# A change to a kernel

A Trainium2 kernel in raw Bass. Each change is traced through the code before it is run; then its result is given, and at the end why.

## The inputs

From the reference program:

~~~python
kernel_name = 'mk_flamingo_gated_d2_seqx_r4_f5c8e8'
~~~

The reference program's inputs, by name, type and shape:

~~~text
x: float32 [4, 512, 256]
ctx_1024: float32 [4, 512, 256]
mask_BxS2_bk1: bool [4, 512]
mask_SxS2_fk1: float32 [512, 512]
g_xattn: float32 [2]
g_ffn: float32 [2]
L0_xattn_relative_bias: float32 [1, 16, 512, 512]
L0_xattn_Wq: float32 [256, 256]
L0_xattn_bq: float32 [256]
L0_xattn_Wk: float32 [256, 256]
L0_xattn_bk: float32 [256]
L0_xattn_Wv: float32 [256, 256]
L0_xattn_bv: float32 [256]
L0_xattn_Wo: float32 [256, 256]
L0_xattn_bo: float32 [256]
L0_ffn_Wp1: float32 [256, 128]
L0_ffn_bp1: float32 [128]
L0_ffn_Wp2: float32 [128, 8]
L0_ffn_bp2: float32 [8]
L0_ffn_W1: float32 [8, 256, 512]
L0_ffn_b1: float32 [8, 512]
L0_ffn_W2: float32 [8, 512, 256]
L0_ffn_b2: float32 [8, 256]
L0_ffn_Wo: float32 [256, 256]
L0_ffn_bo: float32 [256]
L1_xattn_Wq: float32 [256, 256]
L1_xattn_bq: float32 [256]
L1_xattn_Wk: float32 [256, 256]
L1_xattn_bk: float32 [256]
L1_xattn_Wv: float32 [256, 256]
L1_xattn_bv: float32 [256]
L1_xattn_Wo: float32 [256, 256]
L1_xattn_bo: float32 [256]
L1_ffn_gate_w: float32 [8, 256]
L1_ffn_experts_gate_up: float32 [8, 704, 256]
L1_ffn_experts_down: float32 [8, 256, 352]
L1_ffn_shared_gate_w: float32 [704, 256]
L1_ffn_shared_up_w: float32 [704, 256]
L1_ffn_shared_down_w: float32 [256, 704]
L1_ffn_shared_expert_gate_w: float32 [1, 256]
~~~

## The kernel

This version passes the check below. Parts that the changes do not touch are left out, as marked.

~~~python
from contextlib import ExitStack
import concourse.bass as bass
from concourse import mybir
ALU = mybir.AluOpType
ACT = mybir.ActivationFunctionType
F32 = mybir.dt.float32
# ... lines 7 to 12 stand in the diff
N = B * S
DC = D // P
TT = N // P
QT = S // P
E0, F0, NAV = 8, 512, 128
E1, I1, SI = 8, 352, 704
# ... lines 19 to 22 left out
NEG = -1.0e30
MASK_C = -1000000000.0
# ... lines 25 to 30 stand in the diff
    stats_done, mv_done, var_ready = sem(tag + "stats_done"), sem(tag + "mv_done"), sem(tag + "var_ready")
    std_ready, rstd_ready = sem(tag + "std_ready"), sem(tag + "rstd_ready")
# ... lines 33 to 35 left out
    with nc.Block() as block:
        @block.vector
        def _(dve):
# ... lines 39 to 46 left out
            nc.vector.tensor_scalar(sb.rstd[:, :], sb.mv[:, :, 1], EPS, None, ALU.add).then_inc(var_ready, 1)
# ... lines 48 to 58 left out
        def _(act):
            act.wait_ge(var_ready, 1)
            nc.scalar.activation(sb.std[:, :], sb.rstd[:, :], ACT.Sqrt).then_inc(std_ready, 1)
            for g in range(G):
                act.wait_ge(turned, 2 * g + 2)
                nc.scalar.activation(sb.xT[:, 1, g * S:(g + 1) * S], sb.ps[:, (2 * g + 1) % 8, :],
                                     ACT.Copy).then_inc(copied_act, 1)
# ... lines 66 to 135 left out
        def _(pool):
            for n in range(NT):
                pool.wait_ge(mid_done, n + 1)
                nc.gpsimd.tensor_tensor(sb.parts[:, n % 2, 2, :], sb.rest[:, n % 2, :], sb.parts[:, n % 2, 1, :],
                                        ALU.subtract).then_inc(low_done, 1)
        @block.sync
        def _(sp):
            for n in range(NT):
                which, mo, b = place(n)
                sp.wait_ge(low_done, n + 1)
                sp.dma_start(dram.qk[which, :, mo * P:(mo + 1) * P, b * S:(b + 1) * S].rearrange("s p t -> p s t"),
                             sb.parts[:, n % 2, :, :]).then_inc(stored[n % 2], 16)
            for i in range(2):
                sp.wait_ge(stored[i], 16 * (NT // 2))
def attention_phase(nc, sem, sb, at, dram, bias_dram, tag):
    per_head_bias = bias_dram is not None
    K = KS + 1 if per_head_bias else KS
    LOADS = 2 * len(Q_PARTS) + (1 if per_head_bias else 0)
# ... lines 154 to 157 left out
    exp_done = sem(tag + "exp_done")
# ... lines 159 to 165 left out
    out_done = sem(tag + "out_done")
# ... lines 167 to 175 left out
    def before(hg, b):
        return (hg, b - 1) if b else (hg - 1, B - 1)
    def slot(b, j):
# ... lines 179 to 202 left out
            def body(hg, first, last):
                for b in range(1, B):
                    load_qk(hg, b)
                if not last:
                    load_qk(hg + 1, 0)
                    for j in range(HG if per_head_bias else 0):
                        sp.wait_ge(biased, hg * 64 + 4 * (M - HG + j) + 4 + 2)
                        load_bias(hg + 1, j)
# ... lines 211 to 367 left out
        def _(pool):
            pool.nop().then_inc(turned, 8)
            pool.nop().then_inc(av_done, 2)
            pool.nop().then_inc(out_turned, 1)
            def body(hg, first, last):
                for b in range(B):
                    pool.wait_ge(av_done, hg * B + b + 1)
                    src = sb.v[:, b * QT:(b + 1) * QT, :].rearrange("p t (g f) -> p g t f", g=GROUPS)
                    nc.gpsimd.tensor_copy(
                        at.vq[:, b % 2, :, :, 0:DH],
                        src[:, bass.ds(hg, 1), :, :].rearrange("p g t (j d) -> p (g t) j d", j=HG)).then_inc(v_ready, 1)
            groups(pool, body)
def output_phase(nc, sem, sb, w, tag):
    turned, copied, copied_act = sem(tag + "turned"), sem(tag + "copied"), sem(tag + "copied_act")
    bias_added, proj_done, added = sem(tag + "bias_added"), sem(tag + "proj_done"), sem(tag + "added")
    G = TT // 4
    with nc.Block() as block:
# ... lines 385 to 408 left out
        def _(act):
            for g in range(G):
                act.wait_ge(turned, 2 * g + 2)
                nc.scalar.activation(sb.xT[:, 1, g * S:(g + 1) * S], sb.ps[:, 2 * (g % 2) + 1, :],
                                     ACT.Copy).then_inc(copied_act, 1)
        @block.gpsimd
        def _(pool):
            for v in range(TT // 2):
                nc.gpsimd.tensor_tensor(sb.x[:, 2 * v:2 * v + 2, :], sb.x[:, 2 * v:2 * v + 2, :],
                                        w.bo[:, :].unsqueeze(1).to_broadcast([P, 2, D]),
                                        ALU.add).then_inc(bias_added, 1)
        @block.vector
        def _(dve):
# ... lines 422 to 424 left out
            for v in range(TT // 2):
                dve.wait_ge(bias_added, v + 1)
                dve.wait_ge(proj_done, v + 1)
                xs = sb.x[:, 2 * v:2 * v + 2, :].rearrange("p a d -> p (a d)")
                nc.vector.scalar_tensor_tensor(xs, sb.ps[:, 4 + v % 4, :], w.gate, xs,
                                               ALU.mult, ALU.add).then_inc(added, 1)
def routed_ffn_phase(nc, sem, sb, f, args, tag):
    r1_done, r1_kept, r2_done = sem(tag + "r1_done"), sem(tag + "r1_kept"), sem(tag + "r2_done")
    logits_kept, top_done, idx_done = sem(tag + "logits_kept"), sem(tag + "top_done"), sem(tag + "idx_done")
    loaded = [sem(tag + f"loaded{i}") for i in range(2)]
    up_done, gelu_done, down_done = sem(tag + "up_done"), sem(tag + "gelu_done"), sem(tag + "down_done")
    down_kept, out_done, added = sem(tag + "down_kept"), sem(tag + "out_done"), sem(tag + "added")
    hid_added = sem(tag + "hid_added")
    FC = F0 // P
    with nc.Block() as block:
# ... lines 440 to 493 left out
        def _(dve):
# ... lines 495 to 500 left out
            for b in range(B):
# ... lines 502 to 507 left out
                for v in range(2):
# ... lines 509 to 511 left out
                    xs = sb.x[:, t:t + 2, :].rearrange("p a d -> p (a d)")
# ... lines 513 to 515 left out
        def _(pool):
            for v in range(TT // 2):
                xs, hs = sb.x[:, 2 * v:2 * v + 2, :], f.gh[:, v % 2, :, :]
# ... lines 519 to 522 left out
                nc.gpsimd.tensor_scalar(hs, sb.tok[:, 2 * v:2 * v + 2, :], f.gate, None, ALU.mult).then_inc(f.scaled, 1)
                pool.wait_ge(f.scaled, v + 1)
                pool.wait_ge(hid_added, 2 * v + 1)
                nc.gpsimd.tensor_tensor(xs, xs, hs, ALU.add).then_inc(hid_added, 1)
        @block.sync
        def _(sp):
            sp.wait_ge(idx_done, 1)
            for b in range(B):
                e = sp.value_load(f.idx[b:b + 1, 0:1], min_val=0, max_val=E0 - 1)
                if b >= 2:
                    sp.wait_ge(down_done, DC * (b - 1))
                    sp.wait_ge(down_kept, DC * (b - 1))
                s = loaded[b % 2]
                sp.dma_start(f.w1[:, b % 2, :, :], args["L0_ffn_W1"][bass.ds(e, 1), :, :].rearrange(
                    "e (c p) f -> (e p) c f", p=P)).then_inc(s, 16)
                sp.dma_start(f.w2[:, b % 2, :, :], args["L0_ffn_W2"][bass.ds(e, 1), :, :].rearrange(
                    "e (c p) f -> (e p) c f", p=P)).then_inc(s, 16)
                sp.dma_start(f.b1[:, b % 2, :], args["L0_ffn_b1"][bass.ds(e, 1), :, :].rearrange(
# ... lines 541 to 706 stand in the diff
    ctx = ExitStack()
    with ctx:
        names = [0]
        layer_sems, used = [ctx.enter_context(ExitStack())], []
        def sem(name):
            used.append(layer_sems[0].enter_context(nc.semaphore(name)))
            return used[-1]
# ... lines 714 to 718 left out
        def dram(name, shape, dt):
            return nc.dram_tensor(name, shape, dt, kind="Internal").ap()
        sb, buf = Names(), buffers(ctx)
        sb.x = buf("x", [P, TT, D], F32)
        sb.tok = buf("tok", [P, TT, D], F32)
        sb.xT = buf("xT", [P, DC, N], F32)
        sb.ident = buf("ident", [P, P], F32)
        sb.stats = buf("stats", [P, TT, 6], F32)
        sb.mv = buf("mv", [P, TT, 2], F32)
        sb.std = buf("std", [P, TT], F32)
        sb.rstd = buf("rstd", [P, TT], F32)
# ... lines 730 to 740 stand in the diff
            with ExitStack() as mem:
                aw, buf = Names(), buffers(mem)
                aw.o = buf("o", [P, DC, D], F32)
                aw.bo = buf("bo", [P, D], F32)
                sb.v = buf("v", [P, TT, D], F32)
                with ExitStack() as pm:
# ... lines 747 to 758 left out
                    loads_phase(nc, sem, sb, aw, a, layer, x_loaded, scratch, t)
                    layernorm_phase(nc, sem, sb, x_loaded if layer == 0 else None, f"n{layer}_")
                    s2 = Names()
                    s2.qk = scratch.qk[layer]
                    projection_phase(nc, sem, sb, aw, s2, f"p{layer}_")
                with ExitStack() as am:
# ... lines 765 to 769 left out
                    p01 = buf("p", [P, 2, QT, S], F32)
                    t.p = [p01[:, i, :, :] for i in range(2)] + [
                        sb.xT[:, i, :].rearrange("p (t k) -> p t k", t=QT) for i in range(2)]
                    t.pT = buf("pT", [P, HG + 2, QT, S], F32)
                    t.vq = buf("vq", [P, 2, QT, HG, VW], F32)
                    t.oT = buf("oT", [P, S], F32)
                    t.nmax = buf("nmax", [P, 4, QT], F32)
# ... lines 777 to 782 stand in the diff
            with ExitStack() as fm:
                if layer == 0:
# ... lines 785 to 802 left out
                    f.gate, f.gate03, f.scaled = sb.gates[:, 2:3], sb.gate03[:, 0:1], sem("hid_scaled")
# ... lines 804 to 806 left out
                    with nc.Block() as block:
                        @block.sync
                        def _(sp):
                            for s in used:
                                sp.sem_clear(s)
                    layer_sems[0].close()
                    layer_sems[0] = ctx.enter_context(ExitStack())
# ... lines 814 to 833 stand in the diff
                        def _(sp):
# ... lines 835 to 847 stand in the diff
    mask_kept, mask_stored = sem(L + "mask_kept"), sem(L + "mask_stored")
    consts = sem(L + "consts")
    with nc.Block() as block:
        @block.sync
        def _(sp):
            n = 0
            if layer == 0:
                sp.dma_start(sb.rawg[:, 0:2], a["g_xattn"].partition_broadcast(P)).then_inc(loaded, 16)
                sp.dma_start(sb.rawg[:, 2:4], a["g_ffn"].partition_broadcast(P)).then_inc(loaded, 16)
                sp.dma_start(t.m8[:, :], a["keymask"]).then_inc(loaded, 16)
# ... lines 858 to 861 left out
            for dst, src in ((w.qk[:, 0, :, :], a[L + "Wq"]), (w.qk[:, 1, :, :], a[L + "Wk"]),
                             (w.v[:, :, :], a[L + "Wv"]), (w.o[:, :, :], a[L + "Wo"])):
                sp.dma_start(dst, src.rearrange("(c p) n -> p c n", p=P)).then_inc(loaded, 16)
            sp.dma_start(w.bqk[:, 0, :], a[L + "bq"]).then_inc(loaded, 16)
# ... lines 866 to 877 left out
        def _(dve):
            dve.wait_ge(ready, 1)
            nc.vector.tensor_scalar(w.bqk[:, 0, :], w.bqk[:, 0, :], SCALE, None, ALU.mult)
            if layer == 0:
                nc.vector.tensor_scalar(t.mf[:, :], t.m8[:, :].bitcast(U8), 1.0, -NEG, ALU.subtract, ALU.mult).then_inc(mask_kept, 1)
# ... lines 883 to 891 left out
        def _(act):
            if layer == 0:
                act.wait_ge(ready, 1)
                nc.scalar.activation(sb.gates[:, :], sb.rawg[:, :], ACT.Tanh).then_inc(ready2, 1)
        @block.gpsimd
        def _(pool):
            if layer == 0:
                nc.gpsimd.memset(sb.ident[:, :], 0.0).then_inc(consts, 1)
# ... lines 900 to 907 stand in the diff
        @block.gpsimd
        def _(pool):
            nc.gpsimd.memset(at.vq[:, :, :, :, :], 0.0).then_inc(cleared, 1)
            pool.wait_ge(cleared, 1)
            nc.gpsimd.memset(at.vq[:, :, :, :, DH:DH + 1], 1.0).then_inc(cleared, 1)
            if layer == 0:
                pool.wait_ge(cleared, 2)
                nc.gpsimd.memset(at.qs[KS:KS + 1, :, :, :], 1.0)
        if layer == 1:
            @block.sync
            def _(sp):
                sp.dma_start(at.bias[:, 0, :, :], a["mask"].rearrange("(t p) k -> p t k", p=P)).then_inc(loaded, 16)
            @block.vector
            def _(dve):
                dve.wait_ge(loaded, 16)
                nc.vector.tensor_scalar(at.bias[:, 0, :, :], at.bias[:, 0, :, :], MASK_C, None, ALU.mult)
def routed_loads(nc, sem, sb, f, a):
    loaded, ready = sem("rl_loaded"), sem("rl_ready")
# ... lines 926 to 937 left out
        def _(dve):
            dve.wait_ge(ready, 1)
            nc.vector.tensor_scalar(f.bo[:, :], f.bo[:, :], sb.gate03[:, 0:1], None, ALU.mult)
def kernel(**inputs):
# ... lines 942 to 946 left out
    gate, up = i["L1_ffn_shared_gate_w"], i["L1_ffn_shared_up_w"]
    down = i["L1_ffn_shared_down_w"]
    gate_up = _np.concatenate([i["L1_ffn_experts_gate_up"]] + [
# ... lines 950 to 973 left out
    arrays, args = {}, {}
    for name, v in laid.items():
        v = _np.ascontiguousarray(v)
        arrays[f"in_{name}"] = v
        args[name] = nc.dram_tensor(f"in_{name}", v.shape, _mybir.dt.from_np(v.dtype), kind="ExternalInput").ap()
# ... lines 979 to 982 left out
~~~

## The check

Each version is built for the chip and then run in the instruction-level simulator with its race detector on. The run must end, and the outputs must be finite and agree with the reference within bounds. A version can fail by a data race, a semaphore race, a deadlock, NaN or inf, wrong values, a read of memory that it has not written, or a refusal by the build. The simulator fills memory that was never written with NaN and refuses most reads of bytes that still belong to an earlier tile.

## Change 1, to the kernel above

~~~diff
--- before.py
+++ after.py
@@ -7,6 +7,7 @@
 BF16 = mybir.dt.bfloat16
 U32 = mybir.dt.uint32
 U8 = mybir.dt.uint8
+I32 = mybir.dt.int32
 P = 128
 B, S, D = 4, 512, 256
 H, DH = 16, 16
@@ -25,6 +26,7 @@
 Q_PARTS = [0, 1, 2, 0, 1, 0]
 K_PARTS = [0, 0, 0, 1, 1, 2]
 KS = DH * len(Q_PARTS)
+SLOT_TILES = -(-(2 * TT + E1 - 1) // 4) * 4
 def chunks(n):
     return [(a, min(P, n - a)) for a in range(0, n, P)]
 def layernorm_phase(nc, sem, sb, x_loaded, tag):
@@ -541,166 +543,390 @@
                     "e p c -> (e p) c")).then_inc(s, 16)
                 sp.dma_start(f.b2[:, b % 2, :], args["L0_ffn_b2"][bass.ds(e, 1), :, :].rearrange(
                     "e p c -> (e p) c")).then_inc(s, 16)
-def gating_phase(nc, sem, sb, m, tag):
-    logits_done, top_done, idx_done, idxf_done = (sem(tag + n) for n in ("logits_done", "top_done", "idx_done", "idxf_done"))
-    exp_done, chain, shared_done = sem(tag + "exp_done"), sem(tag + "chain"), sem(tag + "shared_done")
-    E = E1
+def mixture_phase(nc, sem, sb, m, args, scr, zeroed, out):
+    E, IC, ST = E1, chunks(I1), SLOT_TILES
+    UP = B * len(IC)
+    logits_done, logits_kept, exp_done = sem("logits_done"), sem("logits_kept"), sem("scores_exp")
+    shared_gate, hot_ready, ranks_done = sem("shared_gate"), sem("hot_ready"), sem("ranks_done")
+    slots_ready, scattered = sem("slots_ready"), sem("scattered")
+    chain = sem("route_chain")
+    half_loaded = [sem(f"half_loaded{i}") for i in range(2)]
+    experts_loaded = sem("experts_loaded")
+    s_up, s_silu, s_prod = sem("shared_up"), sem("shared_silu"), sem("shared_prod")
+    s_down, x_added = sem("shared_down"), sem("x_added")
+    padded = sem("padded")
+    xg_loaded = [sem(f"xg_loaded{i}") for i in range(4)]
+    x_turned = sem("x_turned")
+    xT_kept = sem("xT_kept")
+    up_done = sem("up_done")
+    silu_done = sem("silu_done")
+    prod_done = sem("prod_done")
+    h_turned = sem("h_turned")
+    hT_kept = sem("hT_kept")
+    down_done = sem("down_done")
+    y_kept = sem("y_kept")
+    y_stored = [sem(f"y_stored{i}") for i in range(4)]
+    y_gathered = [sem(f"y_gathered{i}") for i in range(4)]
+    y_added = sem("y_added")
+    out_done = sem("out_done")
+    def shared_tile(half, b, i):
+        return half * UP + b * len(IC) + i
+    def tiles(eng, body):
+        body(0, True, False)
+        with eng.Fori(1, ST // 4 - 1) as it:
+            body(it, False, False)
+        body(ST // 4 - 1, False, True)
     with nc.Block() as block:
+        @block.sync
+        def _(sp):
+            for u in range(4):
+                sp.nop().then_inc(y_stored[u], 16)
+            for half in range(2):
+                sp.dma_start(m.sgu[:, half, :, :], args["gate_up"][E + half].rearrange("(c p) f -> p c f", p=P)
+                             ).then_inc(half_loaded[half], 16)
+                for i, (a, n) in enumerate(IC):
+                    sp.dma_start(m.sdn[0:n, half, i, :], args["down"][E + half, a:a + n, :]
+                                 ).then_inc(half_loaded[half], 16)
+            for e in range(E):
+                sp.dma_start(m.gu[:, e, :, :], args["gate_up"][e].rearrange("(c p) f -> p c f", p=P)
+                             ).then_inc(experts_loaded, 16)
+            for i, (a, n) in enumerate(IC):
+                sp.dma_start(m.dn[0:n, :, i, :], args["down"][0:E, a:a + n, :].rearrange("e p f -> p e f")
+                             ).then_inc(experts_loaded, 16)
+            sp.wait_ge(scattered, 16 * 2 * TT)
+            def slot_tile(buf, it, u):
+                return buf.rearrange("(i u p) d -> i u p d", u=4, p=P)[
+                    bass.ds(it, 1), u, :, :].rearrange("i p d -> (i p) d")
+            def store(it, u):
+                sp.wait_ge(y_kept, it * 4 + (u + 1 + 2))
+                sp.dma_start(slot_tile(scr.ys, it, u), m.y[:, u, :]).then_inc(y_stored[u], 16)
+            def body(it, first, last):
+                for u in range(4):
+                    sp.wait_ge(x_turned, it * 4 + (u + 1))
+                    sp.dma_start(m.xg[:, u, :], slot_tile(scr.xs, it, u)).then_inc(xg_loaded[u], 16)
+                    if not first:
+                        store(it - 1, u)
+                for u in range(4 if last else 0):
+                    store(it, u)
+            tiles(sp, body)
+            for b in range(B):
+                sp.wait_ge(y_added, 2 * QT * (b + 1))
+                sp.dma_start(out[b].rearrange("(t p) d -> p t d", p=P), sb.x[:, b * QT:(b + 1) * QT, :]
+                             ).then_inc(out_done, 16)
+            sp.wait_ge(out_done, 16 * B)
+        @block.gpsimd
+        def _(pool):
+            nc.gpsimd.memset(m.tri[:, 0, :], 1.0).then_inc(padded, 1)
+            pool.wait_ge(padded, 1)
+            nc.gpsimd.memset(m.tri[:, 1, :], 1.0).then_inc(padded, 1)
+            pool.wait_ge(padded, 2)
+            nc.gpsimd.affine_select(out=m.tri[:, 0, :], in_=m.tri[:, 0, :], compare_op=ALU.is_gt, fill=0.0,
+                                    base=0, pattern=[[1, P]], channel_multiplier=-1).then_inc(padded, 1)
+            pool.wait_ge(padded, 3)
+            nc.gpsimd.iota(m.count_i[:, :], pattern=[[1, ST]], base=0, channel_multiplier=0).then_inc(padded, 1)
+            pool.wait_ge(padded, 4)
+            nc.gpsimd.tensor_copy(m.count[:, :], m.count_i[:, :]).then_inc(padded, 1)
+            pool.wait_ge(padded, 5)
+            nc.gpsimd.memset(m.hs[:, :, I1:len(IC) * P], 0.0).then_inc(padded, 1)
+            pool.nop().then_inc(x_turned, 4)
+            pool.wait_ge(zeroed, 16)
+            pool.wait_ge(slots_ready, 1)
+            for t in range(TT):
+                for c in range(2):
+                    pool.indirect_dma_start(
+                        out=scr.xs, out_offset=bass.IndirectOffsetOnAxis(ap=m.slot[:, c, t:t + 1], axis=0),
+                        in_=sb.tok[:, t, :], in_offset=None).then_inc(scattered, 16)
+            for u in range(4):
+                pool.wait_ge(y_stored[u], 16 * (ST // 4 + 1))
+            for t in range(TT):
+                for c in range(2):
+                    n = 2 * t + c
+                    if n >= 4:
+                        pool.wait_ge(y_added, n - 3)
+                    pool.indirect_dma_start(
+                        out=m.yg[:, n % 4, :], out_offset=None, in_=scr.ys,
+                        in_offset=bass.IndirectOffsetOnAxis(ap=m.slot[:, c, t:t + 1], axis=0)
+                    ).then_inc(y_gathered[n % 4], 16)
         @block.tensor
         def _(pe):
+            pe.nop().then_inc(up_done, 2)
+            pe.nop().then_inc(h_turned, 2)
+            pe.nop().then_inc(down_done, 2)
+            def shared_up(half, b):
+                for i, (a, n) in enumerate(IC):
+                    k = shared_tile(half, b, i)
+                    if k >= 2:
+                        pe.wait_ge(s_prod, k - 1)
+                    for g in range(2):
+                        for c in range(DC):
+                            last = nc.tensor.matmul(sb.ps[0:n, 2 * (k % 2) + g, :],
+                                                    m.sgu[:, half, c, g * I1 + a:g * I1 + a + n],
+                                                    sb.xT[:, c, b * S:(b + 1) * S], start=(c == 0), stop=(c == DC - 1))
+                    last.then_inc(s_up, 1)
+            def shared_down(half, b):
+                pe.wait_ge(s_prod, half * UP + (b + 1) * len(IC))
+                for q in range(QT):
+                    d = half * TT + b * QT + q
+                    if d >= 2:
+                        pe.wait_ge(x_added, d - 1)
+                    for i, (a, n) in enumerate(IC):
+                        last = nc.tensor.matmul(sb.ps[:, 4 + q % 2, 0:D], m.h[0:n, b % 2, i, q * P:(q + 1) * P],
+                                                m.sdn[0:n, half, i, :], start=(i == 0), stop=(i == len(IC) - 1))
+                    last.then_inc(s_down, 1)
             for t in range(TT):
                 for c in range(DC):
-                    last = nc.tensor.matmul(sb.ps[:, 0, t * 16:t * 16 + E + 1], sb.xT[:, c, t * P:(t + 1) * P],
+                    last = nc.tensor.matmul(sb.ps[:, 7, t * 16:t * 16 + E + 1], sb.xT[:, c, t * P:(t + 1) * P],
                                             m.gw[:, c, :], start=(c == 0), stop=(c == DC - 1))
             last.then_inc(logits_done, 1)
+            pe.wait_ge(half_loaded[0], 16 * (1 + len(IC)))
+            shared_up(0, 0)
+            shared_up(0, 1)
+            shared_down(0, 0)
+            pe.wait_ge(hot_ready, 1)
+            pe.wait_ge(padded, 3)
+            hot = m.hot[:, 2, :, :].rearrange("p t e -> p (t e)")
+            nc.tensor.matmul(sb.ps[:, 6, 0:TT * E], m.tri[:, 0, :], hot, start=True, stop=True)
+            nc.tensor.matmul(sb.ps[:, 7, 0:TT * E], m.tri[:, 1, :], hot, start=True, stop=True).then_inc(ranks_done, 1)
+            for b in range(2, B):
+                shared_up(0, b)
+                shared_down(0, b - 1)
+            shared_down(0, B - 1)
+            def turn_x(it, u):
+                pe.wait_ge(xg_loaded[u % 4], (it + (u // 4 + 1)) * 16)
+                pe.wait_ge(xT_kept, it * 4 + (u + 1))
+                for c in range(DC):
+                    last = nc.tensor.transpose(sb.ps[:, 4, c * P:(c + 1) * P], m.xg[:, u % 4, c * P:(c + 1) * P],
+                                               sb.ident[:, :])
+                last.then_inc(x_turned, 1)
+            def up(it, u, e):
+                pe.wait_ge(xT_kept, it * 4 + (u + 2))
+                pe.wait_ge(prod_done, it * 4 + (u + 1))
+                for g in range(2):
+                    for c in range(DC):
+                        last = nc.tensor.matmul(
+                            sb.ps[:, 2 * (u % 2) + g, 0:I1], m.xgT[:, u % 2, c, :],
+                            m.gu[:, bass.ds(e, 1), c, g * I1:(g + 1) * I1].rearrange("p e f -> p (e f)"),
+                            start=(c == 0), stop=(c == DC - 1))
+                last.then_inc(up_done, 1)
+            def turn_h(it, u):
+                pe.wait_ge(prod_done, it * 4 + (u + 3))
+                pe.wait_ge(hT_kept, it * 4 + (u + 1))
+                for i in range(len(IC)):
+                    last = nc.tensor.transpose(sb.ps[:, 5, i * P:(i + 1) * P], m.hs[:, u % 2, i * P:(i + 1) * P],
+                                               sb.ident[:, :])
+                last.then_inc(h_turned, 1)
+            def down(it, u, e):
+                pe.wait_ge(hT_kept, it * 4 + (u + 2))
+                pe.wait_ge(y_kept, it * 4 + (u + 1))
+                for i, (a, n) in enumerate(IC):
+                    last = nc.tensor.matmul(sb.ps[:, 6 + u % 2, 0:D], m.hT[0:n, u % 2, i, :],
+                                            m.dn[0:n, bass.ds(e, 1), i, :].rearrange("p e f -> p (e f)"),
+                                            start=(i == 0), stop=(i == len(IC) - 1))
+                last.then_inc(down_done, 1)
+            def expert_of(it, u):
+                col = m.tile_expert[0:1, :].rearrange("p (i u) -> p i u", u=4)[:, bass.ds(it, 1), u]
+                return pe.value_load(col, min_val=0, max_val=E - 1)
+            pe.wait_ge(experts_loaded, 16 * (E + len(IC)))
+            pe.wait_ge(slots_ready, 1)
+            pe.wait_ge(padded, 6)
+            pe.wait_ge(s_prod, UP)
+            pe.wait_ge(x_added, TT)
+            turn_x(0, 0)
+            def body(it, first, last):
+                for u in range(4):
+                    if not (first and u == 0):
+                        turn_h(it, u - 1)
+                    up(it, u, expert_of(it, u))
+                    if not (last and u == 3):
+                        turn_x(it, u + 1)
+                    if not (first and u == 0):
+                        before = (it, u - 1) if u else (it - 1, 3)
+                        down(it, u - 1, expert_of(*before))
+                if last:
+                    turn_h(it, 3)
+                    down(it, 3, expert_of(it, 3))
+            tiles(pe, body)
+            pe.wait_ge(prod_done, ST + 2)
+            pe.wait_ge(hT_kept, ST + 1)
+            pe.wait_ge(half_loaded[1], 16 * (1 + len(IC)))
+            shared_up(1, 0)
+            for b in range(1, B):
+                shared_up(1, b)
+                shared_down(1, b - 1)
+            shared_down(1, B - 1)
+        @block.scalar
+        def _(act):
+            act.nop().then_inc(xT_kept, 1)
+            act.nop().then_inc(hT_kept, 1)
+            act.wait_ge(chain, 1)
+            nc.scalar.activation(m.e[:, :, :], m.e[:, :, :], ACT.Exp).then_inc(exp_done, 1)
+            nc.scalar.activation(m.sw[:, :], m.lg[:, :, E], ACT.Sigmoid).then_inc(shared_gate, 1)
+            def shared_silu(half):
+                for b in range(B):
+                    for i, (a, n) in enumerate(IC):
+                        k = shared_tile(half, b, i)
+                        act.wait_ge(s_up, k + 1)
+                        if k >= 2:
+                            act.wait_ge(s_prod, k - 1)
+                        nc.scalar.activation(m.g[0:n, k % 2, :], sb.ps[0:n, 2 * (k % 2), :],
+                                             ACT.Silu).then_inc(s_silu, 1)
+            def keep_x(it, u):
+                act.wait_ge(x_turned, it * 4 + (u + 1 + 4))
+                act.wait_ge(up_done, it * 4 + (u + 1))
+                nc.scalar.activation(m.xgT[:, u % 2, :, :].rearrange("p c s -> p (c s)"), sb.ps[:, 4, 0:D],
+                                     ACT.Copy).then_inc(xT_kept, 1)
+            def silu(it, u):
+                act.wait_ge(up_done, it * 4 + (u + 1 + 2))
+                nc.scalar.activation(m.gs[:, u % 2, :], sb.ps[:, 2 * (u % 2), 0:I1], ACT.Silu).then_inc(silu_done, 1)
+            def keep_h(it, u):
+                act.wait_ge(h_turned, it * 4 + (u + 1 + 2))
+                act.wait_ge(down_done, it * 4 + (u + 1))
+                nc.scalar.activation(m.hT[:, u % 2, :, :].rearrange("p i s -> p (i s)"),
+                                     sb.ps[:, 5, 0:len(IC) * P], ACT.Copy).then_inc(hT_kept, 1)
+            shared_silu(0)
+            keep_x(0, 0)
+            def body(it, first, last):
+                for u in range(4):
+                    if not (first and u == 0):
+                        keep_h(it, u - 1)
+                    silu(it, u)
+                    if not (last and u == 3):
+                        keep_x(it, u + 1)
+                if last:
+                    keep_h(it, 3)
+            tiles(act, body)
+            shared_silu(1)
         @block.vector
         def _(dve):
-            steps = [0]
+            dve.nop().then_inc(prod_done, 2)
+            dve.nop().then_inc(y_kept, 2)
+            steps, adds = [0], [0]
             def link(ins):
                 steps[0] += 1
                 ins.then_inc(chain, 1)
                 dve.wait_ge(chain, steps[0])
-            lg = sb.ps[:, 0, 0:TT * 16].rearrange("p (t w) -> p t w", w=16)
-            dve.wait_ge(logits_done, 1)
-            for t in range(TT):
-                last = nc.vector.max(m.top[:, t, :], lg[:, t, 0:E])
-            last.then_inc(top_done, 1)
-            dve.wait_ge(top_done, 1)
-            link(nc.vector.tensor_tensor(m.e[:, :, :], lg[:, :, 0:E], m.top[:, :, 0:1].to_broadcast([P, TT, E]),
-                                         ALU.subtract))
-            dve.wait_ge(exp_done, 1)
-            link(nc.vector.tensor_reduce(m.sum[:, :], m.e[:, :, :], mybir.AxisListType.X, ALU.add))
-            link(nc.vector.reciprocal(m.rsum[:, :], m.sum[:, :]))
-            link(nc.vector.tensor_tensor(m.e[:, :, :], m.e[:, :, :], m.rsum[:, :].unsqueeze(2).to_broadcast([P, TT, E]),
-                                         ALU.mult))
-            for t in range(TT):
-                last = nc.vector.max(m.top[:, t, :], m.e[:, t, :])
-            link(last)
-            for t in range(TT):
-                last = nc.vector.max_index(m.idx[:, t, :], m.top[:, t, :], m.e[:, t, :])
-            link(last)
-            link(nc.vector.tensor_copy(m.idxf[:, :, :], m.idx[:, :, :]))
-            iota = m.iota[:, :].unsqueeze(1).to_broadcast([P, TT, E])
-            link(nc.vector.tensor_tensor(m.hot[:, 0, :, :], iota, m.idxf[:, :, 0:1].to_broadcast([P, TT, E]), ALU.is_equal))
-            link(nc.vector.tensor_tensor(m.hot[:, 1, :, :], iota, m.idxf[:, :, 1:2].to_broadcast([P, TT, E]), ALU.is_equal))
-            link(nc.vector.tensor_tensor(m.hot[:, 0, :, :], m.hot[:, 0, :, :], m.hot[:, 1, :, :], ALU.add))
-            link(nc.vector.tensor_tensor(m.e[:, :, :], m.e[:, :, :], m.hot[:, 0, :, :], ALU.mult))
-            link(nc.vector.tensor_scalar(m.w[:, :, 0:E], m.e[:, :, :], m.gate, None, ALU.mult))
-            dve.wait_ge(shared_done, 1)
-            link(nc.vector.tensor_scalar(m.w[:, :, E], m.sw[:, :], m.gate, None, ALU.mult))
-        @block.scalar
-        def _(act):
-            lg = sb.ps[:, 0, 0:TT * 16].rearrange("p (t w) -> p t w", w=16)
-            act.wait_ge(chain, 1)
-            nc.scalar.activation(m.e[:, :, :], m.e[:, :, :], ACT.Exp).then_inc(exp_done, 1)
-            nc.scalar.activation(m.sw[:, :], lg[:, :, E], ACT.Sigmoid).then_inc(shared_done, 1)
-        @block.gpsimd
-        def _(pool):
-            pool.nop().then_inc(idxf_done, 1)
-            pool.nop().then_inc(idx_done, 1)
-def expert_phase(nc, sem, sb, m, args, out, tag):
-    loaded = [sem(tag + f"loaded{i}") for i in range(2)]
-    up_done, silu_done, prod_done = sem(tag + "up_done"), sem(tag + "silu_done"), sem(tag + "prod_done")
-    down_done, added = sem(tag + "down_done"), sem(tag + "added")
-    out_done = sem(tag + "out_done")
-    IC = chunks(I1)
-    NE = E1 + SI // I1
-    UN = len(IC) * B
-    with nc.Block() as block:
-        @block.sync
-        def _(sp):
-            def load(e, par):
-                s = loaded[par]
-                sp.dma_start(m.gu[:, par, :, :], args["gate_up"][bass.ds(e, 1), :, :].rearrange(
-                    "e (c p) f -> (e p) c f", p=P)).then_inc(s, 16)
-                d = args["down"][bass.ds(e, 1), :, :]
+            def by_expert(col):
+                return col.to_broadcast([P, TT, E])
+            def gating():
+                lg = sb.ps[:, 7, 0:TT * 16].rearrange("p (t w) -> p t w", w=16)
+                dve.wait_ge(logits_done, 1)
+                nc.vector.tensor_copy(m.lg[:, :, :], lg[:, :, 0:E + 1]).then_inc(logits_kept, 1)
+                dve.wait_ge(logits_kept, 1)
+                for t in range(TT):
+                    last = nc.vector.max(m.top[:, t, :], m.lg[:, t, 0:E])
+                last.then_inc(logits_kept, 1)
+                dve.wait_ge(logits_kept, 2)
+                link(nc.vector.tensor_tensor(m.e[:, :, :], m.lg[:, :, 0:E], by_expert(m.top[:, :, 0:1]), ALU.subtract))
+                dve.wait_ge(exp_done, 1)
+                link(nc.vector.tensor_reduce(m.sum[:, :], m.e[:, :, :], mybir.AxisListType.X, ALU.add))
+                link(nc.vector.reciprocal(m.rsum[:, :], m.sum[:, :]))
+                link(nc.vector.tensor_tensor(m.e[:, :, :], m.e[:, :, :], by_expert(m.rsum[:, :].unsqueeze(2)), ALU.mult))
+                for t in range(TT):
+                    last = nc.vector.max(m.top[:, t, :], m.e[:, t, :])
+                link(last)
+                for t in range(TT):
+                    last = nc.vector.max_index(m.idx[:, t, :], m.top[:, t, :], m.e[:, t, :])
+                link(last)
+                link(nc.vector.tensor_copy(m.idxf[:, :, :], m.idx[:, :, :]))
+                iota = m.count[:, 0:E].unsqueeze(1).to_broadcast([P, TT, E])
+                dve.wait_ge(padded, 5)
+                for c in range(2):
+                    link(nc.vector.tensor_tensor(m.hot[:, c, :, :], iota, by_expert(m.idxf[:, :, c:c + 1]), ALU.is_equal))
+                nc.vector.tensor_tensor(m.hot[:, 2, :, :], m.hot[:, 0, :, :], m.hot[:, 1, :, :], ALU.add).then_inc(hot_ready, 1)
+                for c in range(2):
+                    link(nc.vector.tensor_tensor(m.sel[:, :, :], m.hot[:, c, :, :], m.e[:, :, :], ALU.mult))
+                    link(nc.vector.tensor_reduce(m.w[:, c, :], m.sel[:, :, :], mybir.AxisListType.X, ALU.add))
+                dve.wait_ge(shared_gate, 1)
+                link(nc.vector.tensor_copy(m.w[:, 2, :], m.sw[:, :]))
+                link(nc.vector.tensor_scalar(m.w[:, :, :], m.w[:, :, :], m.gate, None, ALU.mult))
+            def slots():
+                dve.wait_ge(ranks_done, 1)
+                tile = [P, TT, E]
+                before = sb.ps[:, 6, 0:TT * E].rearrange("p (t e) -> p t e", e=E)
+                link(nc.vector.tensor_copy(m.total[:, :, :], sb.ps[:, 7, 0:TT * E].rearrange("p (t e) -> p t e", e=E)))
+                for e in range(E):
+                    last = nc.vector.tensor_tensor_scan(m.upto[:, :, e], m.tri[:, 1, 0:TT], m.total[:, :, e], 0.0,
+                                                        ALU.mult, ALU.add)
+                link(last)
+                link(nc.vector.tensor_scalar(m.edge[:, :], m.count[:, 0:TT], float(P), None, ALU.mult))
+                link(nc.vector.tensor_tensor(m.above[:, :, :], m.upto[:, TT - 1, :].unsqueeze(2).to_broadcast([P, E, TT]),
+                                             m.edge[:, :].unsqueeze(1).to_broadcast([P, E, TT]), ALU.is_gt))
+                link(nc.vector.tensor_reduce(m.tiles[:, :], m.above[:, :, :], mybir.AxisListType.X, ALU.add))
+                link(nc.vector.tensor_tensor_scan(m.ends[:, :], m.tri[:, 1, 0:E], m.tiles[:, :], 0.0, ALU.mult, ALU.add))
+                link(nc.vector.tensor_tensor(m.starts[:, :], m.ends[:, :], m.tiles[:, :], ALU.subtract))
+                link(nc.vector.tensor_scalar(m.starts[:, :], m.starts[:, :], float(P), None, ALU.mult))
+                link(nc.vector.tensor_tensor(m.upto[:, :, :], m.upto[:, :, :], m.total[:, :, :], ALU.subtract))
+                link(nc.vector.tensor_tensor(m.upto[:, :, :], m.upto[:, :, :], before, ALU.add))
+                link(nc.vector.tensor_tensor(m.upto[:, :, :], m.upto[:, :, :],
+                                             m.starts[:, :].unsqueeze(1).to_broadcast(tile), ALU.add))
+                for c in range(2):
+                    link(nc.vector.tensor_tensor(m.sel[:, :, :], m.hot[:, c, :, :], m.upto[:, :, :], ALU.mult))
+                    link(nc.vector.tensor_reduce(m.slotf[:, c, :], m.sel[:, :, :], mybir.AxisListType.X, ALU.add))
+                link(nc.vector.tensor_copy(m.slot[:, :, :], m.slotf[:, :, :]))
+                link(nc.vector.tensor_tensor(m.past[:, :, :], m.count[:, :].unsqueeze(2).to_broadcast([P, ST, E]),
+                                             m.ends[:, :].unsqueeze(1).to_broadcast([P, ST, E]), ALU.is_ge))
+                link(nc.vector.tensor_reduce(m.tile_f[:, :], m.past[:, :, :], mybir.AxisListType.X, ALU.add))
+                link(nc.vector.tensor_scalar(m.tile_f[:, :], m.tile_f[:, :], float(E - 1), None, ALU.min))
+                nc.vector.tensor_copy(m.tile_expert[:, :], m.tile_f[:, :]).then_inc(slots_ready, 1)
+            def shared_prod(half, b):
                 for i, (a, n) in enumerate(IC):
-                    sp.dma_start(m.dn[0:n, par, i, :], d[:, a:a + n, :].rearrange("e p f -> (e p) f")).then_inc(s, 16)
-            load(0, 0)
-            load(1, 1)
-            with sp.Fori(0, NE // 2 - 1) as ee:
-                for par in range(2):
-                    sp.wait_ge(down_done, ee * (2 * TT) + (par + 1) * TT + 2 * QT)
-                    load(ee * 2 + (par + 2), par)
-            for g in range(4):
-                sp.wait_ge(added, NE * TT - TT + 4 * (g + 1) + 4)
-                sp.dma_start(out.rearrange("b (t p) d -> p (b t) d", p=P)[:, 4 * g:4 * g + 4, :],
-                             sb.x[:, 4 * g:4 * g + 4, :]).then_inc(out_done, 16)
-            sp.wait_ge(out_done, 64)
-        LOADS = 1 + len(IC)
-        def experts(eng, body):
-            with eng.Fori(0, NE // 2) as ee:
-                for par in range(2):
-                    body(ee, par)
-        @block.tensor
-        def _(pe):
-            pe.nop().then_inc(down_done, 2 * QT)
-            def up(ee, par, b, i):
-                a, n = IC[i]
-                k = par * UN + b * len(IC) + i
-                pe.wait_ge(prod_done, ee * (2 * UN) + k + 1)
-                for half in range(2):
-                    for c in range(DC):
-                        last = nc.tensor.matmul(sb.ps[0:n, 2 * (k % 2) + half, :],
-                                                m.gu[:, par, c, half * I1 + a:half * I1 + a + n],
-                                                sb.xT[:, c, b * S:(b + 1) * S], start=(c == 0), stop=(c == DC - 1))
-                last.then_inc(up_done, 1)
-            def down(ee, par, b):
-                pe.wait_ge(prod_done, ee * (2 * UN) + par * UN + (b + 1) * len(IC) + 2)
+                    k, g = shared_tile(half, b, i), half * B + b
+                    dve.wait_ge(s_silu, k + 1)
+                    if i == 0 and g >= 2:
+                        dve.wait_ge(s_down, QT * (g - 1))
+                    nc.vector.tensor_tensor(m.h[0:n, b % 2, i, :], m.g[0:n, k % 2, :],
+                                            sb.ps[0:n, 2 * (k % 2) + 1, :], ALU.mult).then_inc(s_prod, 1)
+            def shared_add(half, b):
                 for q in range(QT):
-                    k = par * TT + b * QT + q
-                    pe.wait_ge(added, ee * (2 * TT) + k + 1)
-                    for i, (a, n) in enumerate(IC):
-                        last = nc.tensor.matmul(sb.ps[:, 4 + q, 0:D], m.h[0:n, b % 2, i, q * P:(q + 1) * P],
-                                                m.dn[0:n, par, i, :], start=(i == 0), stop=(i == len(IC) - 1))
-                    last.then_inc(down_done, 1)
-            def body(ee, par):
-                pe.wait_ge(loaded[par], (ee + 1) * (16 * LOADS))
-                for b in range(B):
-                    for i in range(len(IC)):
-                        up(ee, par, b, i)
-                    if b >= 1:
-                        down(ee, par, b - 1)
-                down(ee, par, B - 1)
-            experts(pe, body)
-        @block.scalar
-        def _(act):
-            act.nop().then_inc(silu_done, 2)
-            def body(ee, par):
-                for b in range(B):
-                    for i, (a, n) in enumerate(IC):
-                        k = par * UN + b * len(IC) + i
-                        act.wait_ge(up_done, ee * (2 * UN) + k + 1)
-                        act.wait_ge(prod_done, ee * (2 * UN) + k + 1)
-                        nc.scalar.activation(m.g[0:n, k % 2, :], sb.ps[0:n, 2 * (k % 2), :],
-                                             ACT.Silu).then_inc(silu_done, 1)
-            experts(act, body)
-        @block.vector
-        def _(dve):
-            dve.nop().then_inc(prod_done, 2)
-            dve.nop().then_inc(added, 4)
-            def add(ee, par, b):
-                for q in range(QT):
-                    k = par * TT + b * QT + q
                     t = b * QT + q
-                    dve.wait_ge(down_done, ee * (2 * TT) + k + 1 + 2 * QT)
-                    wcol = m.w[:, t, :].rearrange("p (u v) -> p u v", v=2)[:, bass.ds(ee, 1), par:par + 1]
-                    nc.vector.scalar_tensor_tensor(sb.x[:, t, :], sb.ps[:, 4 + q, 0:D],
-                                                   wcol.rearrange("p u v -> p (u v)"), sb.x[:, t, :],
-                                                   ALU.mult, ALU.add).then_inc(added, 1)
-            def body(ee, par):
-                for b in range(B):
-                    for i, (a, n) in enumerate(IC):
-                        k = par * UN + b * len(IC) + i
-                        dve.wait_ge(silu_done, ee * (2 * UN) + k + 1 + 2)
-                        if i == 0:
-                            dve.wait_ge(down_done, ee * (2 * TT) + par * TT + (b + 1) * QT)
-                        nc.vector.tensor_tensor(m.h[0:n, b % 2, i, :], m.g[0:n, k % 2, :],
-                                                sb.ps[0:n, 2 * (k % 2) + 1, :], ALU.mult).then_inc(prod_done, 1)
-                    if b >= 1:
-                        add(ee, par, b - 1)
-                add(ee, par, B - 1)
-            experts(dve, body)
+                    dve.wait_ge(s_down, half * TT + t + 1)
+                    nc.vector.scalar_tensor_tensor(sb.x[:, t, :], sb.ps[:, 4 + q % 2, 0:D], m.w[:, 2, t:t + 1],
+                                                   sb.x[:, t, :], ALU.mult, ALU.add).then_inc(x_added, 1)
+            def expert_add(b):
+                dve.wait_ge(x_added, TT + (b + 1) * QT)
+                for t in range(b * QT, (b + 1) * QT):
+                    for c in range(2):
+                        n = 2 * t + c
+                        if c == 1:
+                            dve.wait_ge(y_added, n)
+                        dve.wait_ge(y_gathered[n % 4], 16 * (n // 4 + 1))
+                        nc.vector.scalar_tensor_tensor(sb.x[:, t, :], m.yg[:, n % 4, :], m.w[:, c, t:t + 1],
+                                                       sb.x[:, t, :], ALU.mult, ALU.add).then_inc(y_added, 1)
+            gating()
+            shared_prod(0, 0)
+            shared_prod(0, 1)
+            shared_add(0, 0)
+            slots()
+            for b in range(2, B):
+                shared_prod(0, b)
+                shared_add(0, b - 1)
+            shared_add(0, B - 1)
+            def prod(it, u):
+                dve.wait_ge(silu_done, it * 4 + (u + 1))
+                dve.wait_ge(h_turned, it * 4 + (u + 1))
+                nc.vector.tensor_tensor(m.hs[:, u % 2, 0:I1], m.gs[:, u % 2, :], sb.ps[:, 2 * (u % 2) + 1, 0:I1],
+                                        ALU.mult).then_inc(prod_done, 1)
+            def keep_y(it, u):
+                dve.wait_ge(down_done, it * 4 + (u + 1 + 2))
+                dve.wait_ge(y_stored[u], (it + 1) * 16)
+                nc.vector.tensor_copy(m.y[:, u, :], sb.ps[:, 6 + u % 2, 0:D]).then_inc(y_kept, 1)
+            def body(it, first, last):
+                for u in range(4):
+                    prod(it, u)
+                    if u:
+                        keep_y(it, u - 1)
+                    elif not first:
+                        keep_y(it - 1, 3)
+                if last:
+                    keep_y(it, 3)
+            tiles(dve, body)
+            shared_prod(1, 0)
+            for b in range(1, B):
+                shared_prod(1, b)
+                shared_add(1, b - 1)
+                expert_add(b - 1)
+            shared_add(1, B - 1)
+            expert_add(B - 1)
 class Names:
     pass
 def build(nc, a, out):
@@ -730,11 +956,13 @@
         sb.gates = buf("gates", [P, 4], F32)
         sb.rawg = buf("rawg", [P, 4], F32)
         sb.gate03 = buf("gate03", [P, 1], F32)
-        sb.iota = buf("iota", [P, E1], F32)
+        sb.zeros = buf("zeros", [P, D], F32)
         sb.ps = ctx.enter_context(nc.psum_tensor("ps", [P, 8, 512], F32))
         x_loaded = [sem(f"x_loaded{i}") for i in range(4)]
         scratch = Names()
         scratch.keymask = dram("keymask_scratch", [B, S], BF16)
+        scratch.xs = dram("slots_in", [SLOT_TILES * P, D], F32)
+        scratch.ys = dram("slots_out", [SLOT_TILES * P, D], F32)
         scratch.qk = [dram(f"qk_scratch{i}", [2, 3, D, N], BF16) for i in range(2)]
         for layer in range(2):
             L = f"L{layer}_"
@@ -777,6 +1005,16 @@
                     t.rsum = buf("rsum", [P, QT, HG], F32)
                     s2.keymask = scratch.keymask
                     attention_setup(nc, sem, sb, t, a, layer, f"s{layer}_")
+                    if layer == 1:
+                        zeroed, cleared0 = sem("zeroed"), sem("zeros_ready")
+                        with nc.Block() as block:
+                            @block.gpsimd
+                            def _(pool):
+                                nc.gpsimd.memset(sb.zeros[:, :], 0.0).then_inc(cleared0, 1)
+                                pool.wait_ge(cleared0, 1)
+                                pool.dma_start(scratch.xs.rearrange("(r p) d -> p r d", p=P),
+                                               sb.zeros[:, :].unsqueeze(1).to_broadcast([P, SLOT_TILES, D])
+                                               ).then_inc(zeroed, 16)
                     attention_phase(nc, sem, sb, t, s2, a["bias"] if layer == 0 else None, f"a{layer}_")
                 aw.gate = sb.gates[:, layer:layer + 1]
                 output_phase(nc, sem, sb, aw, f"o{layer}_")
@@ -814,20 +1052,46 @@
                 else:
                     m, buf = Names(), buffers(fm)
                     m.gw = buf("gw", [P, DC, E1 + 1], F32)
+                    m.lg = buf("lg", [P, TT, E1 + 1], F32)
                     m.top = buf("top", [P, TT, 8], F32)
                     m.e = buf("e", [P, TT, E1], F32)
                     m.sum = buf("sum", [P, TT], F32)
                     m.rsum = buf("rsum", [P, TT], F32)
                     m.idx = buf("idx", [P, TT, 8], U32)
                     m.idxf = buf("idxf", [P, TT, 8], F32)
-                    m.hot = buf("hot", [P, 2, TT, E1], F32)
-                    m.w = buf("w", [P, TT, E1 + 2], F32)
+                    m.hot = buf("hot", [P, 3, TT, E1], F32)
+                    m.sel = buf("sel", [P, TT, E1], F32)
+                    m.w = buf("w", [P, 3, TT], F32)
                     m.sw = buf("sw", [P, TT], F32)
-                    m.gu = buf("gu", [P, 2, DC, 2 * I1], F32)
-                    m.dn = buf("dn", [P, 2, 3, D], F32)
+                    m.tri = buf("tri", [P, 2, P], F32)
+                    m.count_i = buf("count_i", [P, SLOT_TILES], I32)
+                    m.count = buf("count", [P, SLOT_TILES], F32)
+                    m.total = buf("total", [P, TT, E1], F32)
+                    m.upto = buf("upto", [P, TT, E1], F32)
+                    m.edge = buf("edge", [P, TT], F32)
+                    m.above = buf("above", [P, E1, TT], F32)
+                    m.tiles = buf("tiles", [P, E1], F32)
+                    m.ends = buf("ends", [P, E1], F32)
+                    m.starts = buf("starts", [P, E1], F32)
+                    m.slotf = buf("slotf", [P, 2, TT], F32)
+                    m.slot = buf("slot", [P, 2, TT], U32)
+                    m.past = buf("past", [P, SLOT_TILES, E1], F32)
+                    m.tile_f = buf("tile_f", [P, SLOT_TILES], F32)
+                    m.tile_expert = buf("tile_expert", [P, SLOT_TILES], I32)
+                    m.sgu = buf("sgu", [P, 2, DC, 2 * I1], F32)
+                    m.sdn = buf("sdn", [P, 2, 3, D], F32)
+                    m.gu = buf("gu", [P, E1, DC, 2 * I1], F32)
+                    m.dn = buf("dn", [P, E1, 3, D], F32)
                     m.g = buf("g", [P, 2, S], F32)
                     m.h = buf("h", [P, 2, 3, S], F32)
-                    m.gate, m.iota = sb.gates[:, 3:4], sb.iota
+                    m.xg = buf("xg", [P, 4, D], F32)
+                    m.xgT = buf("xgT", [P, 2, DC, P], F32)
+                    m.gs = buf("gs", [P, 2, I1], F32)
+                    m.hs = buf("hs", [P, 2, 3 * P], F32)
+                    m.hT = buf("hT", [P, 2, 3, P], F32)
+                    m.y = buf("y", [P, 4, D], F32)
+                    m.yg = buf("yg", [P, 4, D], F32)
+                    m.gate = sb.gates[:, 3:4]
                     gw_loaded = sem("gw_loaded")
                     with nc.Block() as block:
                         @block.sync
@@ -835,13 +1099,7 @@
                             sp.dma_start(m.gw[:, :, :], a["gate_w"].rearrange("(c p) e -> p c e", p=P)).then_inc(gw_loaded, 16)
                             sp.wait_ge(gw_loaded, 16)
                     layernorm_phase(nc, sem, sb, None, "n3_")
-                    gating_phase(nc, sem, sb, m, "g_")
-                    wcopy = sem("wcopy")
-                    with nc.Block() as block:
-                        @block.vector
-                        def _(dve):
-                            nc.vector.tensor_copy(m.w[:, :, E1 + 1], m.w[:, :, E1]).then_inc(wcopy, 1)
-                    expert_phase(nc, sem, sb, m, a, out, "e_")
+                    mixture_phase(nc, sem, sb, m, a, scratch, zeroed, out)
 def loads_phase(nc, sem, sb, w, a, layer, x_loaded, scratch, t):
     L = f"L{layer}_xattn_"
     loaded, ready, ready2 = sem(L + "loaded"), sem(L + "ready"), sem(L + "ready2")
@@ -900,8 +1158,6 @@
                 pool.wait_ge(consts, 1)
                 nc.gpsimd.affine_select(out=sb.ident[:, :], in_=sb.ident[:, :], compare_op=ALU.not_equal, fill=1.0,
                                         base=0, pattern=[[-1, P]], channel_multiplier=1).then_inc(consts, 1)
-                for e in range(E1):
-                    nc.gpsimd.memset(sb.iota[:, e:e + 1], float(e))
 def attention_setup(nc, sem, sb, at, a, layer, tag):
     loaded, cleared, onesrow = sem(tag + "loaded"), sem(tag + "cleared"), sem(tag + "onesrow")
     with nc.Block() as block:
~~~

### Trace

1. Hunks in order.
 - I32 and SLOT_TILES are added. With TT = 16 and E1 = 8, SLOT_TILES = ceil(39/4)*4 = 40.
 - `gating_phase` and `expert_phase` give way to `mixture_phase`. It uses PSUM banks 0 to 7, about 41 semaphores, and DRAM `xs` and `ys` of 5120 x 256.
 - `sb.iota` is replaced by `sb.zeros`, 1024 bytes.
 - A new layer-1 Block zeroes `xs` with a Pool DMA.
 - The layer-1 buffers are enlarged.
 - The `wcopy` block and the iota memsets are removed.

2. Space in the layer-1 FFN scope. x, tok and xT take 49152 bytes. gu takes 45056, sgu 11264, dn 24576, sdn 6144, g 4096, h 12288, and xg, y and yg 12288. xgT, gs, hs and hT take 11008, and the small buffers about 11 KB. The sum is near 187 KB against about 208 KiB usable, so it fits. The attention scope grows by 1 KiB; its total cannot be formed from the printed lines.

3. Zeroing of `xs`. The memset of `sb.zeros` increments `cleared0`, Pool waits for it, and the DMA increments `zeroed`. Nothing rewrites `sb.zeros`. Before scattering, Pool does `wait_ge(zeroed, 16)`. The layer-0 sem clear runs earlier, so it cannot touch this count.

4. Gating. Logits go to bank 7 as 16 groups, each finished before the next start flag. DVE copies them to `m.lg`; ACT reads `m.lg` and `m.e` after chain 1, which follows that copy. Does each DVE read of a fresh result have a wait? `link` waits after each operation, and the two unlinked producers, for `m.lg` and the first `m.top`, are waited through `logits_kept` 1 and 2. `m.count` is read after `padded` >= 5. The Pool sequence is tri0 = 1, tri1 = 2, select = 3, iota = 4, copy = 5, hs pad = 6, so 5 is the float copy.

5. Ranks. `affine_select` keeps 1 where i - p > 0. As lhsT, out[i] sums hot[p] over p < i, an exclusive rank. PE waits `hot_ready` and `padded` >= 3. Banks 6 and 7 are free, because the logits copy precedes `hot_ready`. DVE waits `ranks_done`, which sits on the second matmul, and matmuls complete in order. The scan with ones gives the inclusive sum over token tiles; subtracting total and adding `before` and `starts` gives a unique slot. `tiles` counts edges 128*j below the total, at most 16 per expert, which equals TT. All experts need at most 39 tiles, inside 40. `past` counts ends <= tile index, which is the expert, clamped to 7. Every DVE operand pair has at most one PSUM tensor.

6. Shared half 0. Tile k uses banks 2*(k%2) and the next. `up` k >= 2 waits `s_prod` >= k-1, meaning prod k-2 is done. `m.g` uses the same count. Down d uses bank 4 + q%2 and waits `x_added` >= d-1, so add d-2 has finished. `m.h` for g >= 2 waits `s_down` >= 4*(g-1), exactly the downs of g-2. By order: PE runs up0, up1, down0, ranks, up2, down1, up3, down2, down3. DVE runs gating, prod0, prod1, add0, slots, prod2, add1, prod3, add2, add3. At prod3 DVE needs `s_down` 8, i.e. down1, which needs `x_added` up to 7 from add1, issued before prod3. No cycle.

7. Scatter. Pool waits `slots_ready`, which follows the linked `m.slot` copy. 32 DMAs share `scattered`, and SP waits for the full 512, so partial counts cannot deceive it. Do two scatters overlap in DRAM? The rows are unique by step 5, within each DMA too. A detector that took the whole `scr.xs` as the footprint would object; nothing printed tells which it does.

8. Tile pipeline, n = 4*it + u, trips 0, 1..8, 9.
 - Load n waits `x_turned` >= n+1. With the seed of 4, that means turn n-4 is done. Load 0 passes on the seed alone.
 - turn_x n waits `xT_kept` >= n+1, the keep of n-1, so bank 4 is free. The call with u = 4 waits `xg_loaded[0]` >= (it+2)*16, right for the next trip.
 - keep_x n waits `up_done` >= n+1, so up n-2 has read xgT. up n waits `xT_kept` n+2 and `prod_done` n+1, covering banks 0 to 3 and, transitively, `m.gs`.
 - prod n waits `h_turned` n+1, so turn_h n-2 has read hs. turn_h waits prod n and keep_h n-1.
 - keep_h waits down n-2. down waits keep_h n and keep_y n-2 for bank 6 + u%2.

9. Does u = -1 go wrong? turn_h(it, -1) waits `prod_done` >= 4*it + 2 = n+3 for n = 4*it - 1. Parity -1 % 2 is 1, matching u = 3, and down's bank is 7, matching keep_y(it-1, 3). The expert comes from (it-1, 3). These agree. On the first trip the u = 0 calls are skipped; the last trip finishes tile 39.

10. Stores. keep_y(it, u) waits `y_stored[u]` >= (it+1)*16. At it = 0 the SP nop's 16 meets it, and store 0 can only follow keep_y 0. At it = 1 the value is 32, after the full store 0. The Trainium skill says a DMA semaphore must be 0 at first DMA use; here it holds 16. The counts remain multiples of 16 and the page's hazard, two DMAs in flight on one semaphore, is absent. Whether the builder objects is not printed. Store n-4 follows load n on SP; it needs down n-4, which PE issues after turn n-2, whose load is already queued. No cycle. The last trip adds stores 36..39.

11. Padding reads. turn_h reads all 384 columns of hs. Columns 352..383 are written by the Pool memset for both parities, and PE waits `padded` >= 6. dn and sdn rows 96..127 of chunk 2 are unwritten but all reads use 0:n. `tile_expert` is read after `slots_ready`, and weights after `experts_loaded` >= 176, all 11 DMAs.

12. Phase changes. Before tiles PE waits `s_prod` 12 and `x_added` 16, freeing banks 0 to 5; DVE's bank 6 and 7 reads precede `slots_ready`. After tiles PE waits `prod_done` 42 and `hT_kept` 41, and up(39) already waited keep_x 39. So banks 0 to 5 are free while DVE may still read bank 7 in keep_y.

13. Gather. Pool waits each `y_stored[u]` >= 176 = 16 + 10*16, so all of `ys` has landed. Gather n waits `y_added` >= n-3, so add n-4 has read its buffer. DVE waits `y_gathered[n%4]` >= 16*(n//4+1), one DMA in flight per semaphore. `x` is protected by `x_added` >= 16 + 4(b+1) for c = 0 and `y_added` >= n for c = 1. For half 1, the read of `x[t]` after half 0 is ordered by PE's `x_added` >= 16 and then `s_down`. Output b waits `y_added` >= 8(b+1), all adds of that batch.

14. Values. Weights are softmax at the top two times gate, and the shared weight is sigmoid times gate for both halves, as the removed code had. `sb.tok` must be the normed tokens that xT transposes; its writer is in left-out layernorm lines.

15. Weighing. No printed line gives a race, cycle or wrong value. The riskiest new access is the Pool gather of `ys`, closed by `pool.wait_ge(y_stored[u], 16 * (ST // 4 + 1))`. Left over are the seeded DMA semaphore, the detector's view of 32 unordered scatters, register use for PE's `value_load` calls, and unseen attention space. The forecast is a pass.

Verdict before the run: it passes the check (chance of passing: 77 in 100).

### Result

The version passed the check.

## Why change 1 passed

A near version failed with a data race:

~~~text
RaceCondition: Single-core race (core 0)
READ(hs_112) without proper synchronization with prior op WRITE(hs_112) which is Pool instruction #125, but this READ is only synchronized with Pool instructions through #124.
Prior Instruction I-11356 :  PL Memset wait:S[padded]>=5 out=[dt.float32@hs_112_set+352:[[768, 128], [384, 2], [1, 32]]] mode=Const constant=0  update:S[padded]++1
[cut]
~~~

From that version to this one (the hunks that bear on the fault; 4 others are left out):

~~~diff
--- before.py
+++ after.py
@@ -726,4 +729,5 @@
             pe.wait_ge(experts_loaded, 16 * (E + len(IC)))
             pe.wait_ge(slots_ready, 1)
+            pe.wait_ge(padded, 6)
             pe.wait_ge(s_prod, UP)
             pe.wait_ge(x_added, TT)
~~~

The easy break was the padding of `m.hs`. `prod` writes only columns 0:I1 (352), while `turn_h` transposes three 128-column blocks, 384 in all. Columns 352 to 383 come solely from Pool's `nc.gpsimd.memset(m.hs[:, :, I1:len(IC) * P], 0.0)`, which raises `padded` from 5 to 6.

`pe.wait_ge(padded, 6)`, placed before the tile loop, orders that memset before every `turn_h`.

The near version lacked the line. Its PE waited for `padded` >= 3 and for `slots_ready`. The latter follows DVE's `dve.wait_ge(padded, 5)`, so it covers Pool only up to the copy into `m.count`. The message says exactly this: the read of `hs_112` is synchronized through #124, and the prior write, #125, is the Memset with `wait:S[padded]>=5`, offset 352 and 32 columns. The message cuts off the reader; it is likely the first `turn_h` transpose. `prod_done` cannot help, since DVE never waits for the sixth increment.

The rule comes from the message and from the skill page on the architecture: engines run in parallel and order only through semaphores. Four other hunks between the versions are not printed; they are marked as not bearing on the fault.

The trace in hindsight. The forecast was right. Step 11 decided it: all 384 columns are read, and PE waits for `padded` >= 6. Step 15 ranked the gather as riskiest, yet the run of the near version failed at the padding.

Step 6 is false in "which needs `x_added` up to 7 from add1": down1 covers d = 4 to 7 and waits for `x_added` >= d-1, so at most 6. Add1 still precedes prod3, so the absence of a cycle stands.

The pass settles, for this checker, the SP nops that seed `y_stored`, the 32 scatters into `scr.xs`, the registers for `value_load`, and the attention space. Step 14 rested on left-out layernorm lines for `sb.tok`; the values agreed. The chip itself was not run.

To carry over: when a transpose reads padding columns that another engine cleared once, check that what the reader waits for covers that memset, and not merely a chain that stops one increment earlier.
